# Transformer block with modulated layer norm, attention and routed experts

A Trainium2 kernel in raw Bass, and a series of changes to it. Each change is traced through the code, then its result is given.

The kernel runs in phases: setup, query/key/value projection, attention, routing with the shared expert, routed experts, and a final combination. Inside a phase every engine has its own instruction stream, and named semaphores with running thresholds order them; in projection, attention and routing the batch loops peel the first and last trip around a `Fori`. Attention handles 16 groups of four heads: the tensor engine works on one group's scores while it issues 64 score pieces for the next group's row maxima, and the sync engine moves sums and inverses through DRAM. Routing handles eight chunks of 512 tokens in two alternating slots and scatters token rows into per-expert lists with indirect DMAs. The expert phase then walks tiles of 128 list rows through two matmuls, with `env.down_w` as the second weight.

## The inputs

The reference program's inputs, by name, type and shape:

~~~text
L0_attn_x: float32 [4, 1024, 256]
L0_attn_w_qkv: float32 [768, 256]
L0_attn_b_qkv: float32 [768]
L0_attn_w_o: float32 [256, 256]
L0_attn_b_o: float32 [256]
L0_ffn_gate_weight: float32 [32, 256]
L0_ffn_e_score_correction_bias: float32 [32]
L0_ffn_experts_gate_up: float32 [32, 256, 256]
L0_ffn_experts_down: float32 [32, 256, 128]
L0_ffn_shared_gate_w: float32 [256, 256]
L0_ffn_shared_up_w: float32 [256, 256]
L0_ffn_shared_down_w: float32 [256, 256]
L0_c: float32 [4, 256]
L0_wmod: float32 [256, 1536]
~~~

## The kernel

This version passes the check below. Parts that the changes do not touch are left out, as marked.

~~~python
from contextlib import ExitStack
import concourse.bass as bass
from concourse import mybir
from concourse.alu_op_type import AluOpType as ALU
ACT = mybir.ActivationFunctionType
F32 = mybir.dt.float32
BF16 = mybir.dt.bfloat16
I32 = mybir.dt.int32
AX = mybir.AxisListType
P = 128
B, S, D = 4, 1024, 256
H, HD = 16, 16
T = B * S
KC = D // P
CH = 512
TPC = CH // P
CPB = S // CH
LN_EPS = 1e-5
HG = 4
NG = H // HG
KT = S // P
QROWS = 6 * HD
Q_PART = (0, 0, 0, 1, 1, 2)
K_PART = (0, 1, 2, 0, 1, 0)
HI, MID, LO = range(3)
E, TOPK = 32, 6
GROUPS, TOPG = 8, 4
EPG = E // GROUPS
INTER = 128
SHARED = 256
ROUTED_SCALE = 2.5
WORD = 4
EBITS = 5
TILES = (T * TOPK - E) // P + E
CAP = T + P
LIST_ROWS = E * CAP + E * P
ROW = D + E
RES_ROWS = T * TOPK + 2 * E * P
SA, CA, GA, SB_, CB, GB = range(6)
class Env:
    pass
def wait(eng, sem, value):
    if not isinstance(value, int) or value > 0:
        eng.wait_ge(sem, value)
# ... lines 45 to 75 left out
def setup_phase(nc, env):
    with ExitStack() as ctx:
        def sb(name, shape, dt):
            return ctx.enter_context(nc.sbuf_tensor(name, shape, dt))
# ... lines 80 to 85 left out
        psC = ctx.enter_context(nc.psum_tensor("psC", [P, 4, KC, B], F32))
        psB = ctx.enter_context(nc.psum_tensor("psB", [P, 4, 512], F32))
# ... lines 88 to 93 left out
        def _(sp):
            sp.dma_start(cT[:], env.cT.rearrange("(k p) b -> p k b", p=P)).then_inc(loads, 16)
            sp.dma_start(wmod_sb[:], env.wmod.rearrange("(k p) n -> p k n", p=P)).then_inc(loads, 16)
            sp.dma_start(env.wqkv[:], env.wqkvT.rearrange("s (k p) n -> p s k n", p=P)).then_inc(loads, 16)
            sp.dma_start(env.bqk[:], env.bqk_d).then_inc(loads, 16)
            sp.dma_start(env.bv_bc[:], env.bv_d.to_broadcast([P, D])).then_inc(loads, 16)
            sp.wait_ge(loads, 16 * n_loads)
        @block.gpsimd
        def _(pool):
            nc.gpsimd.memset(env.ident[:], 0.0).then_inc(zero, 1)
            pool.wait_ge(zero, 1)
            nc.gpsimd.affine_select(out=env.ident[:], in_=env.ident[:], compare_op=ALU.not_equal, fill=1.0, base=0,
                                    pattern=[[-1, P]], channel_multiplier=1).then_inc(zero, 1)
            pool.wait_ge(zero, 2)
        @block.scalar
        def _(act):
            act.wait_ge(loads, 16 * n_loads)
            nc.scalar.activation(scT[:], cT[:], ACT.Silu).then_inc(silu, 1)
# ... lines 112 to 155 left out
def projection_phase(nc, env):
    NCH = B * CPB
    QKT = 2 * KC
    with ExitStack() as ctx:
        def sb(name, shape, dt):
            return ctx.enter_context(nc.sbuf_tensor(name, shape, dt))
# ... lines 162 to 175 left out
        psT = ctx.enter_context(nc.psum_tensor("psT", [P, KC, CH], F32))
        psQK = ctx.enter_context(nc.psum_tensor("psQK", [P, QKT, CH], F32))
        psV = ctx.enter_context(nc.psum_tensor("psV", [P, 2, 2, D], F32))
# ... lines 179 to 185 left out
        def over_batches(eng, body):
            body(0, False)
            with eng.Fori(1, B - 1) as b:
                body(b, False)
            body(B - 1, True)
        block = ctx.enter_context(nc.Block())
        @block.sync
        def _(sp):
            def load(c, u):
                wait(sp, normed, c - 1)
                sp.dma_start(xin[:, u], x_d[bass.ds(c, 1)].rearrange("o p i d -> (o p) i d")).then_inc(x_in[u], 16)
# ... lines 197 to 206 left out
            def body(b, last):
                for u in range(CPB):
                    c = b * CPB + u
                    if not last:
                        load(c + 2, u)
                    store(c, b, u)
# ... lines 213 to 215 left out
            for j in range(QKT):
                sp.wait_ge(qk_stored[j], 16 * NCH)
            for u in range(CPB):
                sp.wait_ge(v_stored[u], 16 * NG * B)
        @block.vector
        def _(dve):
            LN_LINKS = 8
            def norm(c, b, u):
# ... lines 224 to 232 left out
                for i in range(TPC):
                    ins = nc.vector.tensor_scalar(xhat[:, u, i], xin[:, u, i], mean[:, u, i:i + 1], rstd[:, u, i:i + 1],
                                                  ALU.subtract, ALU.mult)
                ins.then_inc(normed, 1)
            def split(c, j):
                dve.wait_ge(p0_ok, QKT * c + j + 1)
# ... lines 239 to 251 left out
            def body(b, last):
                for u in range(CPB):
                    c = b * CPB + u
                    if not (last and u == CPB - 1):
                        norm(c + 1, b + (u + 1) // 2, (u + 1) % 2)
                    for j in range(QKT):
                        split(c, j)
                        if j:
                            split_last(c, j - 1)
                    split_last(c, QKT - 1)
                    values(c, b, u)
            nc.vector.memset(vst[:, :, :, :, HD:2 * HD], 1.0).then_inc(ones_ok, 1)
            dve.wait_ge(ones_ok, 1)
            norm(0, 0, 0)
            over_batches(dve, body)
        @block.scalar
        def _(act):
# ... lines 269 to 284 left out
            def second(c, j):
                act.wait_ge(r_ok, QKT * c + j + 1)
                nc.scalar.activation(parts[:, j, MID], rest[:, j], ACT.Copy).then_inc(p1_ok, 1)
            def body(b, last):
                for u in range(CPB):
                    c = b * CPB + u
                    if not (last and u == CPB - 1):
                        deviation(c + 1, (u + 1) % 2)
                    for j in range(QKT):
                        evacuate(c, j)
                        if j:
                            second(c, j - 1)
                    second(c, QKT - 1)
                    if not (last and u == CPB - 1):
                        modulate(c + 1, b + (u + 1) // 2, (u + 1) % 2)
# ... lines 300 to 328 left out
            def body(b, last):
                for u in range(CPB):
                    c = b * CPB + u
                    queries_keys(c, u)
                    if not (last and u == CPB - 1):
                        turn(c + 1, (u + 1) % 2)
                    values(c, u)
            turn(0, 0)
            over_batches(pe, body)
def attention_phase(nc, env):
    QH = S // 512
    STEPS = QH * KT
    UNITS = HG * (S // P) * 2
    UNIT_STEPS = 13
    RING = 3
    LOADS = 13
    NGR = B * NG
    with ExitStack() as ctx:
        def sb(name, shape, dt):
            return ctx.enter_context(nc.sbuf_tensor(name, shape, dt))
        qa = [sb(f"q_rows{g}", [QROWS + 1, HG, S], BF16) for g in range(NG)]
        ka = [sb(f"k_rows{g}", [QROWS + 1, HG, S], BF16) for g in range(NG)]
        va = [sb(f"v_cols{g}", [P, KT, HG * 2 * HD], F32) for g in range(NG)]
        probs = sb("probs", [P, 2, HG, 512], F32)
        o_sb = sb("o_sb", [P, HD, S // HD], F32)
        den = sb("den", [HG * HD, S // HD], F32)
        inverse = sb("inverse", [HG * HD, S // HD], F32)
        piece_max = sb("piece_max", [P, 2, HG * KT], F32)
        row_max = sb("row_max", [P, HG * KT], F32)
        neg_max = sb("neg_max", [P, HG * KT], BF16)
        neg_max_t = sb("neg_max_t", [P, HG * KT], BF16)
        psE = ctx.enter_context(nc.psum_tensor("psE", [P, 2, 2, 512], F32))
        psM = ctx.enter_context(nc.psum_tensor("psM", [P, RING, 512], F32))
        psO = ctx.enter_context(nc.psum_tensor("psO", [P, 512], F32))
        (ones_ok, scored, exp_ok, summed, piece_done, piece_read, max_ready, max_stored, max_there, o_read,
         o_stored, den_in, inverted, inv_stored, ch) = (
            env.sem("att_" + n) for n in ("ones_ok", "scored", "exp_ok", "summed", "piece_done", "piece_read",
                                          "max_ready", "max_stored", "max_there", "o_read", "o_stored", "den_in", "inverted", "inv_stored",
                                          "chain"))
        loaded = [env.sem(f"att_loaded{g}") for g in range(NG)]
        def over_batches(eng, body):
            body(0, False)
            with eng.Fori(1, B - 1) as b:
                body(b, False)
            body(B - 1, True)
        def units_of(s):
            return range(*(min(UNITS, -(-UNITS * n // UNIT_STEPS)) for n in (s, s + 1)))
        block = ctx.enter_context(nc.Block())
        @block.sync
        def _(sp):
            def load(b, g):
                for r in range(6):
                    for n, (rows, part) in enumerate(((qa, Q_PART[r]), (ka, K_PART[r]))):
                        sp.dma_start(
                            rows[g][HD * r:HD * (r + 1)],
                            env.qk_parts[n, part, bass.ds(b, 1), g // 2, (g % 2) * HG * HD:(g % 2 + 1) * HG * HD, :]
                            .rearrange("o (h d) t -> (o d) h t", d=HD)).then_inc(loaded[g], 16)
                sp.dma_start(va[g][:], env.v_d[bass.ds(b, 1), g].rearrange("o p k n -> (o p) k n")
                             ).then_inc(loaded[g], 16)
            def put_max(group, g):
                sp.wait_ge(max_ready, group + 1)
                for n in range(P // 32):
                    sp.dma_start(env.max_d[:, n], neg_max_t[32 * n:32 * n + 32, :]).then_inc(max_stored, 16)
                sp.wait_ge(max_stored, 4 * 16 * (group + 1))
                sp.dma_start(qa[g][QROWS:QROWS + 1].rearrange("o h t -> o (h t)"),
                             env.max_d.rearrange("h n r -> (h n r)").unsqueeze(0)).then_inc(max_there, 16)
            def store(b, g):
                sp.wait_ge(o_read, QH * (b * NG + g + 1))
                for j in range(HG):
                    at = 2 * HD * j
                    sp.dma_start(env.o_d[bass.ds(b, 1), g * HG + j].rearrange("o r d a -> (o d) r a"),
                                 o_sb[at:at + HD]).then_inc(o_stored, 16)
                    sp.dma_start(env.den_d[bass.ds(b, 1), g, j], o_sb[at + HD:at + HD + 1]).then_inc(o_stored, 16)
            def load_sums(b, g):
                sp.wait_ge(o_stored, 16 * 2 * HG * (b * NG + g + 1))
                sp.dma_start(den[:], env.den_d[bass.ds(b, 1), g].rearrange("o j r a -> (o j r) a")).then_inc(den_in, 16)
            def store_inverse(b, g):
                sp.wait_ge(inverted, b * NG + g + 1)
                sp.dma_start(env.inv_d[bass.ds(b, 1), g * HG:(g + 1) * HG].rearrange("o j r d a -> (o j r) d a"),
                             inverse[:].unsqueeze(1).to_broadcast([HG * HD, HD, S // HD])).then_inc(inv_stored, 16)
            def body(b, last):
                for g in range(NG):
                    first = isinstance(b, int) and b == 0 and g == 0
                    before = (b, g - 1) if g else (b - 1, NG - 1)
                    if not first:
                        load_sums(*before)
                    if not (last and g == NG - 1):
                        put_max(b * NG + g + 1, (g + 1) % NG)
                    if not first:
                        store_inverse(*before)
                    if not last:
                        sp.wait_ge(summed, STEPS * (b * NG + g + 1))
                        load(b + 1, g)
                    store(b, g)
            for g in range(NG):
                load(0, g)
            put_max(0, 0)
            over_batches(sp, body)
            load_sums(B - 1, NG - 1)
            store_inverse(B - 1, NG - 1)
            sp.wait_ge(inv_stored, 16 * NGR)
        @block.vector
        def _(dve):
            LINKS = 2
# ... lines 433 to 443 left out
            def invert(group):
                dve.wait_ge(den_in, 16 * (group + 1))
                wait(dve, inv_stored, 16 * group)
                nc.vector.reciprocal(inverse[:], den[:]).then_inc(inverted, 1)
            def body(b, last):
                for g in range(NG):
                    group = b * NG + g
                    more = not (last and g == NG - 1)
                    for n in range(UNITS):
                        if more:
                            piece_maximum(group + 1, n)
                        if n == UNITS // 2 and not (isinstance(group, int) and group == 0):
                            invert(group - 1)
                    if more:
                        finish(group + 1)
            for g in range(NG):
                nc.vector.memset(ka[g][QROWS:QROWS + 1], 1.0).then_inc(ones_ok, 1)
            for n in range(UNITS):
                piece_maximum(0, n)
            finish(0)
            over_batches(dve, body)
            invert(NGR - 1)
        @block.scalar
        def _(act):
            def copy_out(b, g, qh):
                act.wait_ge(summed, STEPS * (b * NG + g) + KT * (qh + 1))
                if qh == 0:
                    wait(act, o_stored, 16 * 2 * HG * (b * NG + g))
                nc.scalar.activation(o_sb[:, :, qh * 32:(qh + 1) * 32], psO[:].rearrange("p (a r) -> p r a", r=HD),
                                     ACT.Copy).then_inc(o_read, 1)
            def body(b, last):
                for g in range(NG):
                    for s in range(STEPS):
                        step = STEPS * (b * NG + g) + s
                        for pair in range(2):
                            act.wait_ge(scored, 2 * step + pair + 1)
                            if pair == 0:
                                wait(act, summed, step - 1)
                            nc.scalar.activation(
                                probs[:, s % 2, 2 * pair:2 * pair + 2], psE[:, pair], ACT.Exp,
                                scale=HD ** -0.5).then_inc(exp_ok, 1)
                        if s == KT:
                            copy_out(b, g, 0)
                        if s == 0 and not (isinstance(b, int) and b == 0 and g == 0):
                            copy_out(b, g - 1, 1)
# ... lines 489 to 491 left out
        def _(pe):
# ... lines 493 to 516 left out
            def body(b, last):
                for g in range(NG):
                    group = b * NG + g
                    ahead = not (last and g == NG - 1)
                    pe.wait_ge(max_there, 16 * (group + 1))
                    if ahead:
                        pe.wait_ge(loaded[(g + 1) % NG], 16 * LOADS * (b + 1 + (g + 1) // NG))
                    for s in range(STEPS):
                        step = STEPS * group + s
                        units = list(units_of(s)) if ahead else []
                        scores(step, g, s, 0)
                        for n in units[:2]:
                            piece(group + 1, (g + 1) % NG, n)
                        scores(step, g, s, 1)
                        for n in units[2:]:
                            piece(group + 1, (g + 1) % NG, n)
                        if s:
                            weighted_values(group, g, s - 1)
                        elif not (isinstance(b, int) and b == 0 and g == 0):
                            weighted_values(group - 1, (g - 1) % NG, STEPS - 1)
            pe.wait_ge(ones_ok, NG)
            pe.wait_ge(loaded[0], 16 * LOADS)
            for n in range(UNITS):
                piece(0, 0, n)
            over_batches(pe, body)
            weighted_values(NGR - 1, NG - 1, STEPS - 1)
def route_phase(nc, env):
    NCH = B * CPB
    SC = SHARED // P
    with ExitStack() as ctx:
        def sb(name, shape, dt=F32):
            return ctx.enter_context(nc.sbuf_tensor(name, shape, dt))
        def ps(name, shape, dt=F32):
            return ctx.enter_context(nc.psum_tensor(name, shape, dt))
# ... lines 551 to 566 left out
        gmatch = sb("gmatch", [P, TPC, GROUPS, TOPG])
        hot, picked = (sb(n, [P, TPC, TOPK, E]) for n in ("hot", "picked"))
        sel = sb("sel", [P, TPC, E], BF16)
        w6 = sb("w6", [P, TPC, TOPK])
        count = sb("count", [P, TPC + 1, E])
        slot6 = sb("slot6", [P, 2, TPC, TOPK], I32)
        iota_e, list_at, pad_at, need_f, need_cum, ones_e = (sb(n, [P, E]) for n in (
            "iota_e", "list_at", "pad_at", "need_f", "need_cum", "ones_e"))
# ... lines 575 to 589 left out
        psGU = ps("psGU", [P, 3, CH])
        BANK = {("g", 0): 0, ("u", 0): 1, ("g", 1): 2, ("u", 1): 0}
        logits, psP = psGP[:, 0:TPC * E], psGP[:, TPC * E:]
        (varied, std_ok, vals_ok, projected, x2_ok, h2_ok, rows_ok, turned, h2T_ok, gated, sc_ok, sel_ok,
         placed, routed, gu_done, silu_ok, a_ok, y_done, y_read, wo_ok, wsd_ok, consts, const_in, ch,
         spare_in, pads_ok, pads_out, down_in, table_ok, table_out, zeroed, marked) = (env.sem("rt_" + n) for n in (
            "varied", "std_ok", "vals_ok", "projected", "x2_ok", "h2_ok", "rows_ok", "turned", "h2T_ok",
            "gated", "sc_ok", "sel_ok", "placed", "routed", "gu_done", "silu_ok", "a_ok", "y_done",
            "y_read", "wo_ok", "wsd_ok", "consts", "const_in", "chain", "spare_in", "pads_ok", "pads_out",
            "down_in", "table_ok", "table_out", "zeroed", "marked"))
        ins, scattered = ([env.sem(f"rt_{n}{u}") for u in range(CPB)] for n in ("in", "scattered"))
        x_d = env.x.rearrange("(c i p) d -> c p i d", i=TPC, p=P)
        LOADS = 2 * KC + 1
        CONST_LOADS = 6
        CONSTS = 10 + WORD
        def over_batches(eng, body):
            body(0, False)
            with eng.Fori(1, B - 1) as b:
                body(b, False)
            body(B - 1, True)
        def none_before(c):
            return isinstance(c, int) and c == 0
        block = ctx.enter_context(nc.Block())
        @block.sync
        def _(sp):
            for to, of in ((wo, env.woT), (gate_w, env.gateT), (wsg, env.wsgT), (wsd, env.wsdT)):
                sp.dma_start(to[:], of.rearrange("(k p) n -> p k n", p=P)).then_inc(const_in, 16)
            sp.dma_start(bo_bc[:], env.bo_d.to_broadcast([P, D])).then_inc(const_in, 16)
            sp.dma_start(ebias[:], env.ebias_d.to_broadcast([P, E])).then_inc(const_in, 16)
            def load(c, b, u):
                wait(sp, x2_ok, c - 1)
                wait(sp, vals_ok, c - 1)
                heads = slice(u * H // CPB, (u + 1) * H // CPB)
                for m in range(KC):
                    for to, of in ((num, env.o_d), (inv, env.inv_d)):
                        sp.dma_start(
                            to[:, u, m].rearrange("p (h a) -> p h a", h=H // CPB),
                            of[bass.ds(b, 1), heads].rearrange("o h (m r) d a -> m (r d) (o h) a", m=KC)[m]
                            ).then_inc(ins[u], 16)
                sp.dma_start(xin[:, u], x_d[bass.ds(c, 1)].rearrange("o p i d -> (o p) i d")).then_inc(ins[u], 16)
            def body(b, last):
                for u in range(CPB):
                    c = b * CPB + u
                    load(c, b, u)
                    part = bass.ds(c * (E // NCH), E // NCH)
                    sp.dma_start(env.down_w[:, part], env.downT[part].rearrange("e p n -> p e n")).then_inc(down_in, 16)
            over_batches(sp, body)
            sp.wait_ge(consts, CONSTS)
            spare = env.lists[E * CAP:LIST_ROWS].rearrange("(k p) n -> p k n", p=P)
            for k in range(E):
                sp.dma_start(spare[:, k, 0:D], pad_row[:, 0:D]).then_inc(spare_in, 16)
            sp.dma_start(spare[:, :, D:ROW], spare_to[:].bitcast(F32)).then_inc(spare_in, 16)
            sp.wait_ge(spare_in, 16 * (E + 1))
            sp.wait_ge(table_ok, 1)
            for n in range(2):
                sp.dma_start(env.table_d[n * P:(n + 1) * P], table[:, n]).then_inc(table_out, 16)
            sp.wait_ge(table_out, 32)
            sp.wait_ge(down_in, 16 * NCH)
        @block.gpsimd
        def _(pool):
            g = nc.gpsimd
            floats = {"allow_small_or_imprecise_dtypes": True}
            g.memset(ones[:], 1.0).then_inc(consts, 1)
            g.iota(iota_e[:], [[1, E]], base=0, channel_multiplier=0, **floats).then_inc(consts, 1)
            g.iota(list_at[:], [[CAP, E]], base=0, channel_multiplier=0, **floats).then_inc(consts, 1)
            g.iota(pad_at[:], [[CAP, E]], base=0, channel_multiplier=1, **floats).then_inc(consts, 1)
            g.iota(tok6[:], [[TOPK * P, TPC]], base=0, channel_multiplier=TOPK, **floats).then_inc(consts, 1)
            g.iota(tile_no[:], [[P, 2], [1, WORD]], base=1 - WORD, channel_multiplier=1, **floats).then_inc(consts, 1)
            for k in range(WORD):
                g.memset(shift_w[:, k:k + 1], float(1 << (EBITS * k))).then_inc(consts, 1)
            g.memset(pad_row[:, 0:D], 0.0).then_inc(consts, 1)
            g.iota(pad_row[:, D:ROW].bitcast(I32), [[P, E]], base=T * TOPK, channel_multiplier=1).then_inc(consts, 1)
            g.iota(spare_to[:], [[P, E], [0, E]], base=T * TOPK + E * P, channel_multiplier=1).then_inc(consts, 1)
            pool.wait_ge(consts, CONSTS - 1)
            g.affine_select(out=before[:], in_=ones[:], compare_op=ALU.is_gt, fill=0.0, base=0, pattern=[[1, P]],
                            channel_multiplier=-1).then_inc(consts, 1)
            def values(c, b, u):
                pool.wait_ge(ins[u], 16 * LOADS * (b + 1))
                wait(pool, projected, c - 1)
                g.tensor_tensor(vals[:, u], num[:, u], inv[:, u], ALU.mult).then_inc(vals_ok, 1)
            def body(b, last):
                for u in range(CPB):
                    c = b * CPB + u
                    if not last:
                        values(c + 2, b + 1, u)
                    pool.wait_ge(rows_ok, c + 1)
                    pool.wait_ge(routed, c + 1)
                    wait(pool, marked, c)
                    g.tensor_tensor(mark[:], pad_row[:, 0:1], pad_row[:, 0:1], ALU.add).then_inc(marked, 1)
                    for i in range(TPC):
                        for j in range(TOPK):
                            g.indirect_dma_start(
                                env.lists[:, :], bass.IndirectOffsetOnAxis(ap=slot6[:, u, i, j:j + 1], axis=0),
                                rows[:, u, i, :], None).then_inc(scattered[u], 16)
            for u in range(CPB):
                values(u, 0, u)
            over_batches(pool, body)
            pool.wait_ge(pads_ok, 1)
            for e in range(E):
                g.indirect_dma_start(env.lists[:, :], bass.IndirectOffsetOnAxis(ap=pad_slot[:, e:e + 1], axis=0),
                                     pad_row[:, :], None).then_inc(pads_out, 16)
            for u in range(CPB):
                pool.wait_ge(scattered[u], 16 * B * TPC * TOPK)
            pool.wait_ge(pads_out, 16 * E)
        @block.scalar
        def _(act):
            a = nc.scalar
            def front(c, b, u):
                act.wait_ge(varied, c + 1)
                a.activation(std[:], var[:], ACT.Sqrt).then_inc(std_ok, 1)
                for k in range(KC):
                    act.wait_ge(turned, KC * c + k + 1)
                    if k == 0:
                        wait(act, gu_done, 2 * SC * (c - 1))
                    a.activation(h2T[:, u, k], psT[:, k], ACT.Copy).then_inc(h2T_ok, 1)
                act.wait_ge(gated, c + 1)
                wait(act, routed, c - 1)
                a.activation(sc[:, u].rearrange("p i e -> p (i e)"), logits, ACT.Sigmoid).then_inc(sc_ok, 1)
            def gate_shared(c):
                for m in range(SC):
                    act.wait_ge(gu_done, 2 * (SC * c + m) + 1)
                    wait(act, a_ok, SC * (c - 1) + m + 1)
                    a.activation(silu[:, m], psGU[:, BANK["g", m]], ACT.Silu).then_inc(silu_ok, 1)
            def copy_rows(c, b, u):
                act.wait_ge(h2_ok, c + 1)
                wait(act, scattered[u], 16 * TPC * TOPK * b)
                a.activation(rows[:, u, :, 0:D], h2[:, u], ACT.Copy).then_inc(rows_ok, 1)
            def body(b, last):
                for u in range(CPB):
                    c = b * CPB + u
                    front(c, b, u)
                    gate_shared(c)
                    copy_rows(c, b, u)
            over_batches(act, body)
        @block.vector
        def _(dve):
            v = nc.vector
            chain = Chain(dve, ch)
            link = chain.link
            def bc(ap, *shape):
                return ap.to_broadcast([P, *shape])
            def scale_out(b):
                wait(dve, projected, CPB * b)
                ga = env.modb[:, bass.ds(b, 1), 0, :]
                v.tensor_tensor(wo_g[:], wo[:], bc(ga, KC, D), ALU.mult)
                v.tensor_tensor(bo_g[:].unsqueeze(1), bo_bc[:].unsqueeze(1), ga, ALU.mult).then_inc(wo_ok, 1)
                dve.wait_ge(wo_ok, b + 1)
            def scale_shared(b):
                v.tensor_tensor(wsd_g[:], wsd[:], bc(env.modb[:, bass.ds(b, 1), 3, :], KC, D),
                                ALU.mult).then_inc(wsd_ok, 1)
            def front(c, b, u):
                def tile(i):
                    return env.x2[:, bass.ds(TPC * c + i, 1)].rearrange("p o d -> p (o d)")
                dve.wait_ge(ins[u], 16 * LOADS * (b + 1))
                link(v.tensor_tensor(xin[:, u], xin[:, u], bc(bo_g[:].unsqueeze(1), TPC, D), ALU.add))
                dve.wait_ge(projected, c + 1)
                v.tensor_tensor(env.x2[:, bass.ds(TPC * c, TPC)], psX[:], xin[:, u], ALU.add).then_inc(x2_ok, 1)
                dve.wait_ge(x2_ok, c + 1)
                v.tensor_copy(mean[:, 0:1], bo_bc[:, 0:1])
                for i in range(TPC):
                    ins_ = v.bn_stats(stats[:, i], tile(i))
                link(ins_)
                mean_and_variance(nc, chain, mean[:], var[:], diff[:], stats[:], varied)
                dve.wait_ge(std_ok, c + 1)
                inverse_deviation(nc, chain, rstd[:], newton[:], std[:], var[:])
                for i in range(TPC):
                    ins_ = v.tensor_scalar(xhat[:, i], tile(i), mean[:, i:i + 1], rstd[:, i:i + 1], ALU.subtract,
                                           ALU.mult)
                link(ins_)
                link(v.tensor_tensor(xhat[:], xhat[:], bc(env.modb[:, bass.ds(b, 1), 2, :], TPC, D), ALU.mult))
                wait(dve, turned, KC * (c - 1))
                wait(dve, rows_ok, c - 1)
                v.tensor_tensor(h2[:, u], xhat[:], bc(env.modb[:, bass.ds(b, 1), 1, :], TPC, D),
                                ALU.add).then_inc(h2_ok, 1)
                dve.wait_ge(h2_ok, c + 1)
            def best(of):
                v.tensor_copy(top_f[:, :, 0:1], of[:, :, 0:1])
                for i in range(TPC):
# ... lines 768 to 773 left out
                link(v.tensor_copy(top_f[:], top_at[:]))
            def pick(of, out):
                link(v.tensor_tensor(picked[:], hot[:], bc(of.unsqueeze(2), TPC, TOPK, E), ALU.mult))
                with nc.allow_low_precision(reason="whole numbers below 2 ** 24, or float32"):
                    link(v.tensor_reduce(out, picked[:], AX.X, ALU.add))
            def route(c, b, u):
# ... lines 780 to 808 left out
                link(v.tensor_tensor(slot[:], slot[:], bc(list_at[:].unsqueeze(1), TPC, E), ALU.add))
                wait(dve, scattered[u], 16 * TPC * TOPK * b)
                pick(slot[:], slot6[:, u])
                link(v.tensor_tensor(picked[:], hot[:], bc(iota_e[:, 0:TOPK].unsqueeze(1).unsqueeze(3), TPC, TOPK, E),
# ... lines 813 to 835 left out
            def body(b, last):
                for u in range(CPB):
                    c = b * CPB + u
                    if u == 0:
                        scale_out(b)
                    front(c, b, u)
                    if not none_before(c):
                        add_shared(c - 1)
                        route(c - 1, b - 1 + u, (u + 1) % 2)
                    if u == 0:
                        scale_shared(b)
                    multiply_shared(c)
# ... lines 848 to 872 left out
        def _(pe):
# ... lines 874 to 883 left out
            def turn(c, u):
                pe.wait_ge(h2_ok, c + 1)
                wait(pe, h2T_ok, KC * c)
                for k in range(KC):
# ... lines 888 to 910 left out
            def shared_out(c, b):
                pe.wait_ge(wsd_ok, b + 1)
                pe.wait_ge(a_ok, SC * (c + 1))
                if isinstance(c, int) and c == NCH - 1:
                    pe.wait_ge(x2_ok, NCH)
                else:
                    pe.wait_ge(x2_ok, c + 2)
# ... lines 918 to 928 left out
            def body(b, last):
                for u in range(CPB):
                    c = b * CPB + u
                    project(c, b, u)
                    if not none_before(c):
                        shared_out(c - 1, b - 1 + u)
                    turn(c, u)
                    gate(c, u)
                    shared_in(c, u)
                    if not none_before(c):
                        place(c - 1)
# ... lines 940 to 942 left out
def expert_phase(nc, env):
    DEEP = 8
    STEPS = TILES + 3
    with ExitStack() as ctx:
        def sb(name, shape, dt=F32):
            return ctx.enter_context(nc.sbuf_tensor(name, shape, dt))
# ... lines 949 to 956 left out
        psX, psGU, psA, psY = (ctx.enter_context(nc.psum_tensor(n, [P, 2, 512], F32)) for n in (
# ... lines 958 to 963 left out
        GROUP = 4
        WEIGHT_LOADS = E // GROUP
# ... lines 966 to 990 left out
        def _(sp):
            sp.dma_start(place[:], env.table_d.unsqueeze(0)).then_inc(place_in, 16)
            for e in range(0, E, GROUP):
                sp.dma_start(gu_w[:, e:e + GROUP], env.guT[e:e + GROUP].rearrange("e (k p) n -> p e k n", p=P)
                             ).then_inc(weights_in, 16)
            sp.wait_ge(place_in, 16)
            def body(t, u):
                if exists(t):
                    row = sp.value_load(place[0:1, bass.ds(t, 1), 0], min_val=0, max_val=LIST_ROWS - P)
                    wait(sp, x_done, t - DEEP + 1)
                    wait(sp, dest_ok, t - DEEP + 1)
                    sp.dma_start(rows[:, u], env.lists[bass.ds(row, P)]).then_inc(rows_in[u], 16)
            over_steps(sp, body)
        @block.tensor
        def _(pe):
            expert = experts(pe)
            def body(t, u):
                if exists(t):
                    wait_rows(pe, t, u)
                    wait(pe, x_ok, t - 1)
                    for k in range(KC):
                        mm = nc.tensor.transpose(psX[:, u % 2, k * P:(k + 1) * P], rows[:, u, k * P:(k + 1) * P],
                                                 env.ident[:])
                    mm.then_inc(x_done, 1)
                if exists(t - 1):
                    n = (u + 1) % 2
                    e = expert(t, u, 1)
                    pe.wait_ge(x_ok, t)
                    wait(pe, act_ok, t - 2)
                    for k in range(KC):
                        mm = nc.tensor.matmul(psGU[:, n, 0:2 * INTER], xT[:, n, k * P:(k + 1) * P],
                                              gu_w[:, bass.ds(e, 1), k].rearrange("p o n -> p (o n)"),
                                              start=(k == 0), stop=(k == KC - 1))
                    mm.then_inc(gu_done, 1)
                if exists(t - 2):
                    pe.wait_ge(act_ok, t - 1)
                    wait(pe, a_ok, t - 3)
                    nc.tensor.transpose(psA[:, u % 2, 0:P], act_e[:, u % 2], env.ident[:]).then_inc(a_done, 1)
                if exists(t - 3):
                    n = (u + 1) % 2
                    e = expert(t, u, 3)
                    pe.wait_ge(a_ok, t - 2)
                    wait(pe, y_ok, t - 4)
                    nc.tensor.matmul(psY[:, n, 0:D], actT[:, n], env.down_w[:, bass.ds(e, 1)].rearrange("p o n -> p (o n)"),
                                     start=True, stop=True).then_inc(y_done, 1)
# ... lines 1036 to 1041 left out
        def _(act):
            def body(t, u):
                if exists(t):
                    act.wait_ge(x_done, t + 1)
                    wait(act, gu_done, t - 1)
                    nc.scalar.activation(xT[:, u % 2], psX[:, u % 2, 0:D], ACT.Copy).then_inc(x_ok, 1)
                if exists(t - 1):
                    n = (u + 1) % 2
                    act.wait_ge(gu_done, t)
                    wait(act, act_ok, t - 2)
                    nc.scalar.activation(silu[:, n], psGU[:, n, 0:INTER], ACT.Silu).then_inc(silu_ok, 1)
            over_steps(act, body)
        @block.vector
        def _(dve):
            expert = experts(dve)
            def body(t, u):
                if exists(t - 2):
                    dve.wait_ge(a_done, t - 1)
                    wait(dve, y_done, t - 4)
                    nc.vector.tensor_copy(actT[:, u % 2], psA[:, u % 2, 0:P]).then_inc(a_ok, 1)
                if exists(t - 1):
                    n = (u + 1) % 2
                    dve.wait_ge(silu_ok, t)
                    wait(dve, a_done, t - 3 + 1)
                    nc.vector.tensor_tensor(act_e[:, n], psGU[:, n, INTER:2 * INTER], silu[:, n],
                                            ALU.mult).then_inc(act_ok, 1)
                if exists(t):
                    e = expert(t, u, 0)
                    dve.wait_ge(x_done, t + 1)
                    wait_round(dve, scattered[u], t, u)
                    nc.vector.tensor_copy(dest[:, u:u + 1], rows[:, u, bass.ds(D + e, 1)].bitcast(I32)
                                          ).then_inc(dest_ok, 1)
                if exists(t - 3):
                    dve.wait_ge(y_done, t - 2)
                    nc.vector.tensor_copy(y[:, (u - 3) % DEEP], psY[:, (u + 1) % 2, 0:D]).then_inc(y_ok, 1)
# ... lines 1077 to 1081 left out
        def _(pool):
            def body(t, u):
                if exists(t - 3):
                    n = (u - 3) % DEEP
                    pool.wait_ge(dest_ok, t - 2)
                    pool.wait_ge(y_ok, t - 2)
                    pool.wait_ge(marked, t - 2)
                    nc.gpsimd.tensor_tensor(mark[:, 0:1], mark[:, 1:2], mark[:, 1:2], ALU.add).then_inc(marked, 1)
                    nc.gpsimd.indirect_dma_start(
                        env.results[:, :], bass.IndirectOffsetOnAxis(ap=dest[:, n:n + 1], axis=0), y[:, n], None
                        ).then_inc(scattered[n], 16)
            nc.gpsimd.memset(mark[:], 0.0).then_inc(marked, 1)
            pool.wait_ge(marked, 1)
            over_steps(pool, body)
            for u in range(DEEP):
                pool.wait_ge(scattered[u], 16 * ((TILES - u + DEEP - 1) // DEEP))
def combine_phase(nc, env):
    TILES_B = S // P
    BUFS = 4
    with ExitStack() as ctx:
        def sb(name, shape, dt=F32):
            return ctx.enter_context(nc.sbuf_tensor(name, shape, dt))
# ... lines 1104 to 1111 left out
        def _(sp):
            def load(t, u):
                wait(sp, summed, t - BUFS + 1)
                sp.dma_start(six[:, u], results[bass.ds(t, 1)].rearrange("o p j d -> (o p) j d")
                             ).then_inc(six_in[u], 16)
            for u in range(BUFS):
                load(u, u)
            with sp.Fori(1, T // P // BUFS) as i:
                for u in range(BUFS):
                    load(BUFS * i + u, u)
# ... lines 1122 to 1132 left out
        def _(dve):
            chain = Chain(dve, ch)
            def tile(i, u, t, b):
# ... lines 1136 to 1138 left out
                w = env.weights[:, bass.ds(t, 1)].rearrange("p o j -> p (o j)")
                for j in range(TOPK):
                    if j == 0:
                        ins = nc.vector.tensor_scalar(acc[:, u, 1], six[:, u, 0], w[:, 0:1], None, ALU.mult)
                    else:
                        ins = nc.vector.scalar_tensor_tensor(
                            out=acc[:, u, (j + 1) % 2], in0=six[:, u, j], scalar=w[:, j:j + 1], in1=acc[:, u, j % 2],
                            op0=ALU.mult, op1=ALU.add)
                    chain.link(ins)
                last = TOPK % 2
                chain.link(nc.vector.tensor_tensor(
                    acc[:, u, 1 - last], acc[:, u, last], env.modb[:, bass.ds(b, 1), 3].rearrange("p o d -> p (o d)"),
# ... lines 1151 to 1157 left out
            batch(0)
            chain.loop(1, B, (TOPK + 1) * TILES_B, batch)
def declare(nc, env, ctx):
    def sb(name, shape, dt):
        return ctx.enter_context(nc.sbuf_tensor(name, shape, dt))
    def dram(name, shape, dt):
        return nc.dram_tensor(name, shape, dt).ap()
    env.sem = lambda name: ctx.enter_context(nc.semaphore(name))
    env.ident = sb("ident", [P, P], F32)
    env.modc = sb("modc", [P, 4, KC, B], F32)
    env.modb = sb("modb", [P, B, 4, D], F32)
    env.qk_parts = dram("qk_parts", (2, 3, B, KC, P, S), BF16)
    env.v_d = dram("v_values", (B, NG, P, KT, HG * 2 * HD), F32)
    env.max_d = dram("maxima", (HG * KT, P // 32, 32), BF16)
    env.o_d = dram("o_sums", (B, H, HD, HD, S // HD), F32)
    env.inv_d = dram("inverse_sums", (B, H, HD, HD, S // HD), F32)
    env.den_d = dram("sums", (B, NG, HG, HD, S // HD), F32)
    env.lists = dram("lists", (LIST_ROWS, ROW), F32)
    env.table_d = dram("tile_table", (2 * P, 2), I32)
    env.results = dram("results", (RES_ROWS, D), F32)
def declare_projection(nc, env, ctx):
    env.wqkv = ctx.enter_context(nc.sbuf_tensor("wqkv", [P, 3, KC, D], F32))
    env.bqk = ctx.enter_context(nc.sbuf_tensor("bqk", [P, 2, KC], F32))
    env.bv_bc = ctx.enter_context(nc.sbuf_tensor("bv_bc", [P, D], F32))
def declare_experts(nc, env, ctx):
    env.x2 = ctx.enter_context(nc.sbuf_tensor("x2", [P, T // P, D], F32))
    env.weights = ctx.enter_context(nc.sbuf_tensor("weights", [P, T // P, TOPK], F32))
    env.down_w = ctx.enter_context(nc.sbuf_tensor("down_w", [P, E, D], F32))
def build(nc, env, ctx):
# ... lines 1187 to 1196 left out
def layout(given):
    import numpy as np
    D_ = given["L0_attn_x"].shape[-1]
    w_qkv = given["L0_attn_w_qkv"].reshape(H, 3, HD, D_)
    b_qkv = given["L0_attn_b_qkv"].reshape(H, 3, HD).transpose(1, 0, 2)
    arrays = {
        "x": given["L0_attn_x"].reshape(T, D),
# ... lines 1204 to 1218 left out
def kernel(**inputs):
# ... lines 1220 to 1224 left out
    aps = {name: nc.dram_tensor(f"in_{name}_dram", a.shape, mybir.dt.from_np(a.dtype), kind="ExternalInput").ap()
# ... lines 1226 to 1231 left out
    env.out = nc.dram_tensor("out_0_dram", (T, D), F32, kind="ExternalOutput").ap()
# ... lines 1233 to 1237 left out
~~~

## The check

Each version is built for the chip and then run in the instruction-level simulator with its race detector on. The run must end, and the outputs must be finite and agree with the reference within bounds. A version can fail by a data race (a PSUM bank conflict among them), a semaphore race, a deadlock, NaN or inf, wrong values, a read of memory that it has not written, or a refusal by the build. The simulator fills memory that was never written with NaN and refuses most reads of bytes that still belong to an earlier tile.

## Change 1, to the kernel above

~~~diff
--- before.py
+++ after.py
@@ -644,7 +644,7 @@
             for n in range(2):
                 sp.dma_start(env.table_d[n * P:(n + 1) * P], table[:, n]).then_inc(table_out, 16)
             sp.wait_ge(table_out, 32)
-            sp.wait_ge(down_in, 16 * NCH)
+            sp.wait_ge(down_in, 16)
         @block.gpsimd
         def _(pool):
             g = nc.gpsimd
~~~

The change lowers the sync engine's last wait in `route_phase` on `down_in` from `16 * NCH` to `16`, while the loop still issues `NCH` loads into `env.down_w`. Two things are to be checked: whether every slice of `env.down_w` has landed before `expert_phase` multiplies by it, and whether the loads not counted by that wait are ordered by some other wait.

The matmul into `psY` reads `env.down_w[:, bass.ds(e, 1)]` behind `a_ok`, `act_ok`, `gu_done` and `x_done`, a chain that starts from transposes of `rows`. The sync engine loads those `rows` in `expert_phase`, after its closing waits in `route_phase`. Whatever those waits establish about `env.down_w` therefore holds at the matmul.

The loop issues `NCH` = 8 DMAs of four experts each, all 32, on the sync queue. Behind them come 33 DMAs on `spare_in`, and `sp.wait_ge(spare_in, 16 * (E + 1))` needs all 528 increments. Each of the 33 has 128 as its slowest dimension on both sides, so it runs on 16 engines.

The Trainium skill's page "DMA: Bandwidth & Descriptors" states that an engine's semaphore increment lands only after every earlier write from that engine. The full `spare_in` count thus covers all eight slices. When the wait on `down_in` is reached, its count is already 128, so the threshold of 16 decides nothing and every expert's weights are in place.

Verdict: it passes the check.

Result: the version passed the check.

## Change 2, on top of change 1

~~~diff
--- before.py
+++ after.py
@@ -394,18 +394,16 @@
                              env.max_d.rearrange("h n r -> (h n r)").unsqueeze(0)).then_inc(max_there, 16)
             def store(b, g):
                 sp.wait_ge(o_read, QH * (b * NG + g + 1))
-                for j in range(HG):
-                    at = 2 * HD * j
-                    sp.dma_start(env.o_d[bass.ds(b, 1), g * HG + j].rearrange("o r d a -> (o d) r a"),
-                                 o_sb[at:at + HD]).then_inc(o_stored, 16)
-                    sp.dma_start(env.den_d[bass.ds(b, 1), g, j], o_sb[at + HD:at + HD + 1]).then_inc(o_stored, 16)
+                sp.dma_start(env.o_d[bass.ds(b, 1), g].rearrange("o p r a -> (o p) r a"), o_sb[:]
+                             ).then_inc(o_stored, 16)
             def load_sums(b, g):
-                sp.wait_ge(o_stored, 16 * 2 * HG * (b * NG + g + 1))
-                sp.dma_start(den[:], env.den_d[bass.ds(b, 1), g].rearrange("o j r a -> (o j r) a")).then_inc(den_in, 16)
+                sp.wait_ge(o_stored, 16 * (b * NG + g + 1))
+                sp.dma_start(den[:], env.o_d[bass.ds(b, 1), g].rearrange("o (j n) r a -> (o j) n r a", n=2 * HD)[:, HD]
+                             ).then_inc(den_in, 16)
             def store_inverse(b, g):
                 sp.wait_ge(inverted, b * NG + g + 1)
-                sp.dma_start(env.inv_d[bass.ds(b, 1), g * HG:(g + 1) * HG].rearrange("o j r d a -> (o j r) d a"),
-                             inverse[:].unsqueeze(1).to_broadcast([HG * HD, HD, S // HD])).then_inc(inv_stored, 16)
+                sp.dma_start(env.inv_d[bass.ds(b, 1), g].rearrange("o j r a -> (o j r) a"), inverse[:]
+                             ).then_inc(inv_stored, 16)
             def body(b, last):
                 for g in range(NG):
                     first = isinstance(b, int) and b == 0 and g == 0
@@ -468,7 +466,7 @@
             def copy_out(b, g, qh):
                 act.wait_ge(summed, STEPS * (b * NG + g) + KT * (qh + 1))
                 if qh == 0:
-                    wait(act, o_stored, 16 * 2 * HG * (b * NG + g))
+                    wait(act, o_stored, 16 * (b * NG + g))
                 nc.scalar.activation(o_sb[:, :, qh * 32:(qh + 1) * 32], psO[:].rearrange("p (a r) -> p r a", r=HD),
                                      ACT.Copy).then_inc(o_read, 1)
             def body(b, last):
@@ -599,7 +597,7 @@
             "down_in", "table_ok", "table_out", "zeroed", "marked"))
         ins, scattered = ([env.sem(f"rt_{n}{u}") for u in range(CPB)] for n in ("in", "scattered"))
         x_d = env.x.rearrange("(c i p) d -> c p i d", i=TPC, p=P)
-        LOADS = 2 * KC + 1
+        LOADS = 2 * HD + 1
         CONST_LOADS = 6
         CONSTS = 10 + WORD
         def over_batches(eng, body):
@@ -619,21 +617,22 @@
             def load(c, b, u):
                 wait(sp, x2_ok, c - 1)
                 wait(sp, vals_ok, c - 1)
+                sums = env.o_d[bass.ds(b, 1)].rearrange("o g (j n) r a -> (o g j) n r a", n=2 * HD)
                 heads = slice(u * H // CPB, (u + 1) * H // CPB)
-                for m in range(KC):
-                    for to, of in ((num, env.o_d), (inv, env.inv_d)):
-                        sp.dma_start(
-                            to[:, u, m].rearrange("p (h a) -> p h a", h=H // CPB),
-                            of[bass.ds(b, 1), heads].rearrange("o h (m r) d a -> m (r d) (o h) a", m=KC)[m]
-                            ).then_inc(ins[u], 16)
+                inverse = env.inv_d[bass.ds(b, 1)].rearrange("o g j r a -> (o g j) r a")
+                for r in range(HD):
+                    part = slice(HD * (r % 8), HD * (r % 8 + 1))
+                    sp.dma_start(num[part, u, r // 8].rearrange("d (h a) -> d h a", h=H // CPB),
+                                 sums[heads, 0:HD, r].rearrange("h d a -> d h a")).then_inc(ins[u], 16)
+                    sp.dma_start(inv[part, u, r // 8].rearrange("d (h a) -> d h a", h=H // CPB),
+                                 inverse[heads, r].unsqueeze(0).to_broadcast([HD, H // CPB, S // HD])
+                                 ).then_inc(ins[u], 16)
                 sp.dma_start(xin[:, u], x_d[bass.ds(c, 1)].rearrange("o p i d -> (o p) i d")).then_inc(ins[u], 16)
             def body(b, last):
                 for u in range(CPB):
-                    c = b * CPB + u
-                    load(c, b, u)
-                    part = bass.ds(c * (E // NCH), E // NCH)
-                    sp.dma_start(env.down_w[:, part], env.downT[part].rearrange("e p n -> p e n")).then_inc(down_in, 16)
+                    load(b * CPB + u, b, u)
             over_batches(sp, body)
+            sp.dma_start(env.down_w[:], env.downT.rearrange("e p n -> p e n")).then_inc(down_in, 16)
             sp.wait_ge(consts, CONSTS)
             spare = env.lists[E * CAP:LIST_ROWS].rearrange("(k p) n -> p k n", p=P)
             for k in range(E):
@@ -697,6 +696,9 @@
             def front(c, b, u):
                 act.wait_ge(varied, c + 1)
                 a.activation(std[:], var[:], ACT.Sqrt).then_inc(std_ok, 1)
+                act.wait_ge(h2_ok, c + 1)
+                wait(act, scattered[u], 16 * TPC * TOPK * b)
+                a.activation(rows[:, u, :, 0:D], h2[:, u], ACT.Copy).then_inc(rows_ok, 1)
                 for k in range(KC):
                     act.wait_ge(turned, KC * c + k + 1)
                     if k == 0:
@@ -710,16 +712,10 @@
                     act.wait_ge(gu_done, 2 * (SC * c + m) + 1)
                     wait(act, a_ok, SC * (c - 1) + m + 1)
                     a.activation(silu[:, m], psGU[:, BANK["g", m]], ACT.Silu).then_inc(silu_ok, 1)
-            def copy_rows(c, b, u):
-                act.wait_ge(h2_ok, c + 1)
-                wait(act, scattered[u], 16 * TPC * TOPK * b)
-                a.activation(rows[:, u, :, 0:D], h2[:, u], ACT.Copy).then_inc(rows_ok, 1)
             def body(b, last):
                 for u in range(CPB):
-                    c = b * CPB + u
-                    front(c, b, u)
-                    gate_shared(c)
-                    copy_rows(c, b, u)
+                    front(b * CPB + u, b, u)
+                    gate_shared(b * CPB + u)
             over_batches(act, body)
         @block.vector
         def _(dve):
@@ -1169,9 +1165,8 @@
     env.qk_parts = dram("qk_parts", (2, 3, B, KC, P, S), BF16)
     env.v_d = dram("v_values", (B, NG, P, KT, HG * 2 * HD), F32)
     env.max_d = dram("maxima", (HG * KT, P // 32, 32), BF16)
-    env.o_d = dram("o_sums", (B, H, HD, HD, S // HD), F32)
-    env.inv_d = dram("inverse_sums", (B, H, HD, HD, S // HD), F32)
-    env.den_d = dram("sums", (B, NG, HG, HD, S // HD), F32)
+    env.o_d = dram("o_sums", (B, NG, P, HD, S // HD), F32)
+    env.inv_d = dram("inverse_sums", (B, NG, HG, HD, S // HD), F32)
     env.lists = dram("lists", (LIST_ROWS, ROW), F32)
     env.table_d = dram("tile_table", (2 * P, 2), I32)
     env.results = dram("results", (RES_ROWS, D), F32)
~~~

The change stores `o_sb` whole, keeps inverses compact and broadcasts them on loading, loads `env.down_w` once, and moves the `rows` copy into `front`. Two things are to be checked: whether the new `o_d` and `inv_d` views deliver each head's sums and inverses to the right rows of `den`, `num` and `inv`, and whether the moved copy's waits on `h2_ok` and `scattered[u]` can always be met.

The store writes `o_sb[:]` whole, so partition 32j + d of `env.o_d` is head 4g + j, dimension d, and 32j + 16 holds its sums. `load_sums` splits the 128 with n = 32 and takes `[:, HD]`, which fills `den` in order (j, r); `inverse` returns in that order. `load` puts each `r` at partitions 16(r % 8) + d, block r // 8, columns (h, a), and broadcasts the inverse over d. That is 32 DMAs plus `xin`, equal to `LOADS` = 33. `o_stored` gains 16 per group, the step of both its waits.

The copy follows `varied` at c + 1, so the vector engine is inside `front(c)`. From there `h2_ok` needs `std_ok`, just signalled, and `turned` at 2(c - 1) and `rows_ok` at c - 1, both reached in earlier chunks. `scattered[u]` counts chunk c - 2. Its scatters need `routed` at c - 1, and `route` for c - 2 precedes `front(c)`. The pool's `values(c)` needs loads and a projection that `front(c)` already awaited. No wait leads back to the copy.

Verdict: it passes the check.

Result: the version passed the check.

## Change 3, on top of change 2

~~~diff
--- before.py
+++ after.py
@@ -339,7 +339,7 @@
     QH = S // 512
     STEPS = QH * KT
     UNITS = HG * (S // P) * 2
-    UNIT_STEPS = 13
+    UNIT_STEPS = 14
     RING = 3
     LOADS = 13
     NGR = B * NG
@@ -597,7 +597,7 @@
             "down_in", "table_ok", "table_out", "zeroed", "marked"))
         ins, scattered = ([env.sem(f"rt_{n}{u}") for u in range(CPB)] for n in ("in", "scattered"))
         x_d = env.x.rearrange("(c i p) d -> c p i d", i=TPC, p=P)
-        LOADS = 2 * HD + 1
+        LOADS = 2 * KC + 1
         CONST_LOADS = 6
         CONSTS = 10 + WORD
         def over_batches(eng, body):
~~~

The change spreads the score pieces over 14 steps and sets `LOADS` in `route_phase` to `2 * KC + 1`, with the DMAs in `load` unchanged. Two things are to be checked: whether `units_of` still covers all `UNITS` pieces within `STEPS`, and whether the waits on `ins[u]` guarantee that `num`, `inv` and `xin` have fully landed before `values` and `front` use them.

The marks 64·n/14, rounded up, run from 0 to 64 at n = 14. The 64 pieces fall into steps 0 to 13 of the 16, four or five per step, each once and in the order in which the vector engine takes their maxima. Steps 14 and 15 are empty, and this place holds.

For one chunk `load` issues two DMAs for each of `HD` = 16 values of `r` and one for `xin`: 33 DMAs, 528 increments on `ins[u]`. `LOADS` is 2 · 2 + 1 = 5, so in `front` for chunk 0 `dve.wait_ge(ins[u], 16 * LOADS * (b + 1))` asks for 80. The 33 are issued with no wait between them, on one semaphore.

The Trainium skill's page "DMA: Bandwidth & Descriptors" says each participating engine counts on its own and an intermediate value does not tell which bytes have landed. The 80 can come from the first five DMAs or from shares of later ones. `xin` is the thirty-third, yet `front` then adds `bo_g` to `xin[:, u]`. `values` meets the same 80 before reading `num` and `inv`.

Verdict: it fails with a semaphore race.

Result: the version failed with a semaphore race.

~~~text
SemaphoreRace: DVE (I-11792) waits for semaphore $181 rt_in0 >= 80, which can be met by SP (I-10489) (incremented it to 16), SP (I-10490) (incremented it to 32), SP (I-10491) (incremented it to 48), SP (I-10492) (incremented it to 64), SP (I-10493) (incremented it to 80) and also by SP (I-10496) (incremented it to 128), SP (I-10497) (incremented it to 144), SP (I-10498) (incremented it to 160), SP (I-10499) (incremented it to 176), SP (I-10500) (incremented it to 192): on hardware the wait may pass after either.
~~~

## Change 4, on top of change 2

~~~diff
--- before.py
+++ after.py
@@ -339,7 +339,7 @@
     QH = S // 512
     STEPS = QH * KT
     UNITS = HG * (S // P) * 2
-    UNIT_STEPS = 13
+    UNIT_STEPS = 14
     RING = 3
     LOADS = 13
     NGR = B * NG
@@ -630,9 +630,11 @@
                 sp.dma_start(xin[:, u], x_d[bass.ds(c, 1)].rearrange("o p i d -> (o p) i d")).then_inc(ins[u], 16)
             def body(b, last):
                 for u in range(CPB):
-                    load(b * CPB + u, b, u)
+                    c = b * CPB + u
+                    load(c, b, u)
+                    part = bass.ds(c * (E // NCH), E // NCH)
+                    sp.dma_start(env.down_w[:, part], env.downT[part].rearrange("e p n -> p e n")).then_inc(down_in, 16)
             over_batches(sp, body)
-            sp.dma_start(env.down_w[:], env.downT.rearrange("e p n -> p e n")).then_inc(down_in, 16)
             sp.wait_ge(consts, CONSTS)
             spare = env.lists[E * CAP:LIST_ROWS].rearrange("(k p) n -> p k n", p=P)
             for k in range(E):
~~~

The change spreads the score pieces over 14 steps and splits the load of `env.down_w` into `NCH` DMAs inside the batch loop, with the final wait on `down_in` kept at 16. Two things are to be checked: whether all slices of `env.down_w` have landed before `expert_phase` reads them, and whether `units_of` still issues every piece before `finish` needs it.

`part` is `bass.ds(c * (E // NCH), E // NCH)`: eight DMAs of four experts cover all 32 and add 128 to `down_in`, of which the closing wait asks for 16. After the loop the sync queue issues 32 DMAs of `pad_row` and one of `spare_to`, each 128 rows and so on 16 engines, and waits for `spare_in` at 528, their full count. By the Trainium skill's page "DMA: Bandwidth & Descriptors", an engine's increment lands only after all its earlier writes, those into `env.down_w` included. Every slice is therefore in SBUF before the sync engine leaves `route_phase` and starts the `rows` loads from which the `psY` matmuls descend.

`finish(group + 1)` stands behind the vector engine's loop over 64 maxima, so it needs piece 63. Rounding 64·n/14 up gives contiguous ranges, and step 13 of the 16 issues 60 to 63. `invert`, met at n = 32, needs nothing of the tensor engine's current group beyond step 0, which holds pieces 0 to 4. The result of `finish` is first needed at the next group's `max_there`. Group 0 takes its pieces from `range(UNITS)` directly.

Verdict: it passes the check.

Result: the version passed the check.
